# A change to a kernel

A Trainium2 kernel in raw Bass. Each change is traced through the code before it is run; then its result is given, and at the end why.

## The inputs

From the reference program:

~~~python
kernel_name = 'mk_seq_preln_d1_jaxref_r8_657a26'
~~~

The reference program's inputs, by name, type and shape:

~~~text
L0_attn_x: float32 [1, 2048, 128]
L0_attn_wq: float32 [128, 128]
L0_attn_bq: float32 [128]
L0_attn_wk: float32 [128, 128]
L0_attn_bk: float32 [128]
L0_attn_wv: float32 [128, 128]
L0_attn_bv: float32 [128]
L0_attn_wo: float32 [128, 128]
L0_attn_bo: float32 [128]
L0_attn_wqi: float32 [64, 128]
L0_attn_bqi: float32 [64]
L0_attn_wki: float32 [64, 128]
L0_attn_bki: float32 [64]
L0_ffn_ln1_w: float32 [128]
L0_ffn_ln1_b: float32 [128]
L0_ffn_w_qkv: float32 [128, 384]
L0_ffn_w_proj: float32 [128, 128]
L0_ffn_ln2_w: float32 [128]
L0_ffn_ln2_b: float32 [128]
L0_ffn_gate_w: float32 [128, 8]
L0_ffn_gate_b: float32 [8]
L0_ffn_w1: float32 [8, 128, 512]
L0_ffn_w2: float32 [8, 512, 128]
~~~

## The kernel

This version passes the check below. Parts that the changes do not touch are left out, as marked.

~~~python
from contextlib import ExitStack
import concourse.bass as bass
from concourse import mybir
F32 = mybir.dt.float32
BF16 = mybir.dt.bfloat16
I32 = mybir.dt.int32
ALU = mybir.AluOpType
ACT = mybir.ActivationFunctionType
AX_X = mybir.AxisListType.X
P = 128
S = 2048
D = 128
H = 16
DH = D // H
WORK = 64
ASSOC = S - WORK
TOPK = 64
IDX = 64
E = 8
HID = 4 * D
EPS = 1e-5
SCALE = float(DH) ** -0.5
QG = 512
GROUPS = S // QG
TPG = QG // P
TILES = S // P
PASSES = 2
PAIRS = H // 2
PPP = PAIRS // PASSES
STEPS = TILES * PPP
GSTEPS = PASSES * STEPS
SLOTS = 6
KQ = SLOTS * DH
KROWS = KQ + 3
VW = DH + 1
Q_PART = (0, 0, 0, 1, 1, 2)
K_PART = (0, 1, 2, 0, 1, 0)
BIG = 3.3895313892515355e38
TAKEN = -3.0e38
TIE = 2.0 ** -100
SHIFT = (0.0, 48.0)
LIMIT = (72.0, 116.0)
XROUND = 8
TOPK_OPS = 4 + 2 * XROUND + 1
def topk_step(k):
    return 24 + (k * 6) // 5
def build(nc, in_, out):
    ctx = ExitStack()
    with ctx:
        def sb(name, shape, dt):
            return ctx.enter_context(nc.sbuf_tensor(name, shape, dt))
        def ps(name, shape, dt):
            return ctx.enter_context(nc.psum_tensor(name, shape, dt))
        def sem(name):
            return ctx.enter_context(nc.semaphore(name))
        x = sb("x", [P, TILES, D], F32)
        xT = sb("xT", [P, S], F32)
        Qs = sb("Qs", [P, 2, S], BF16)
        Ks = sb("Ks", [P, 2, S], BF16)
        KA = sb("KA", [P, PAIRS, S], BF16)
        QA = sb("QA", [P, H, QG], BF16)
        VA = sb("VA", [P, TILES, H, VW], F32)
        Pb = sb("Pb", [P, 4, 2 * QG], F32)
        MT = sb("MT", [P, 2, TILES, QG], BF16)
        Mq = sb("Mq", [P, 2, S], BF16)
        sw = sb("sw", [P, ASSOC], F32)
        tie = sb("tie", [P, S], F32)
        kiT = sb("kiT", [IDX, S], F32)
        qiT = sb("qiT", [IDX, S], F32)
        OT = sb("OT", [P, PASSES, 2, QG], F32)
        msc = OT[0:H, 0, :, :]
        att = sb("att", [P, TPG, D], F32)
        attT = sb("attT", [P, QG], F32)
        Ms = sb("Ms", [H, 3, QG], BF16)
        mx = sb("mx", [P, TILES, H], F32)
        ngm = sb("ngm", [P, TILES, H], F32)
# ... lines 77 to 82 left out
        rt = sb("rt", [P, TILES], F32)
        mhalf = sb("mhalf", [P, TILES], F32)
        top8 = sb("top8", [P, 8], F32)
        rec = sb("rec", [P, 2, H], F32)
        kn = sb("kn", [H, GROUPS], F32)
        kd = sb("kd", [H, 2 + H], F32)
        fl = sb("fl", [P, 4], F32)
        fli = sb("fli", [1, 2], I32)
        ident = sb("ident", [P, P], F32)
        identb = sb("identb", [P, P], BF16)
        ones = sb("ones", [H, P], F32)
        hmask = sb("hmask", [P, H], F32)
# ... lines 95 to 120 left out
        lm = sb("lm", [P, TPG], F32)
        oh = sb("oh", [P, TPG, E], F32)
        acc = attT[:, :].rearrange("p (t d) -> p t d", d=D)
        Sp = ps("Sp", [P, 4, QG], F32)
        Po = ps("Po", [P, 2, QG], F32)
        X = ps("X", [P, 2, QG], F32)
        qd = [nc.dram_tensor(f"q_rows{a}", [D, SLOTS, S], BF16).ap() for a in range(2)]
        kd_ = [nc.dram_tensor(f"k_rows{a}", [D, SLOTS, S], BF16).ap() for a in range(2)]
        md = [nc.dram_tensor(f"shift_rows{a}", [3, H, S], BF16).ap() for a in range(2)]
# ... lines 130 to 133 left out
        s_id0 = sem("identity_zeroed")
        s_id = sem("identity_ready")
        s_init = sem("vector_init_done")
        s_var = sem("variance_ready")
        s_pow = sem("rsqrt_guess_ready")
        s_xg = sem("normalised_tiles_ready")
        s_xt_ps = sem("tiles_transposed")
# ... lines 141 to 166 left out
        s_flag = sem("flag_ready")
        s_qd = sem("q_rows_stored")
        s_kd = sem("k_rows_stored")
        s_md = sem("shift_rows_stored")
# ... lines 171 to 173 left out
        s_exp = sem("weights_exp_done")
# ... lines 175 to 181 left out
        s_res = sem("residual_added")
        s_idx_ps = sem("index_scores_ready")
        s_idx = sem("index_scores_copied")
        s_mq = sem("mask_ready")
        s_mt = [sem(f"mask_transposed{i}") for i in range(2)]
# ... lines 187 to 192 left out
        s_fin = sem("result_ready")
        s_out = sem("result_stored")
        s_chain = sem("vector_chain")
        block = ctx.enter_context(nc.Block())
        @block.sync
        def _(sp):
            for g in range(GROUPS):
# ... lines 200 to 215 left out
            def store_parts(a):
                for part, slots, dram, done in ((Ks, K_PART, kd_[a], s_kd), (Qs, Q_PART, qd[a], s_qd)):
                    sp.wait_ge(s_ks if part is Ks else s_qs, GROUPS * (a + 1))
                    for slot in range(SLOTS):
                        src = part[:, slots[slot], :] if slots[slot] < 2 else Lo[:, int(part is Ks), :]
                        sp.dma_start(dram[:, slot, :], src).then_inc(done, 16)
            def load_k(a):
                sp.wait_ge(s_kd, 16 * SLOTS * (a + 1))
                if a:
                    sp.wait_ge(s_qk, GROUPS * GSTEPS)
                else:
                    sp.wait_ge(s_init, 1)
                rows = kd_[a].rearrange("(j hx d) s n -> hx (d s) j n", hx=2, d=DH)
                for hx in range(2):
                    sp.dma_start(KA[64 * hx:64 * hx + KQ, :, :], rows[hx]).then_inc(s_ka, 16)
            def store_shifts(a):
                for g in range(GROUPS):
                    sp.wait_ge(s_ms, GROUPS * a + g + 1)
                    sp.dma_start(md[a].rearrange("s h n -> h s n")[:, :, g * QG:(g + 1) * QG], Ms[:, :, :]
                                 ).then_inc(s_md, 16)
            def load_q(G, hh):
                a, g = divmod(G, GROUPS)
                if g == 0 and hh == 0:
                    sp.wait_ge(s_qd, 16 * SLOTS * (a + 1))
                    sp.wait_ge(s_md, 16 * GROUPS * (a + 1))
                if 2 * G + hh >= 2:
                    sp.wait_ge(s_qk, STEPS * (2 * G + hh - 1))
                cols = slice(g * QG, (g + 1) * QG)
                rows = qd[a].rearrange("(j hx d) s n -> hx (d s) j n", hx=2, d=DH)
                shifts = md[a].rearrange("s (j hx) n -> hx s j n", hx=2)
                js = slice(hh * PPP, (hh + 1) * PPP)
                half = QA[:, :, :].rearrange("p (j hx) n -> p hx j n", hx=2)
                for hx in range(2):
                    sp.dma_start(half[64 * hx:64 * hx + KQ, hx, js, :], rows[hx][:, js, cols]).then_inc(s_qa[hh], 16)
                    sp.dma_start(half[64 * hx + KQ:64 * hx + KROWS, hx, js, :], shifts[hx][:, js, cols]
                                 ).then_inc(s_qa[hh], 16)
            def transpose_mask(t):
                sp.wait_ge(s_mq, t + 1)
                g, tt = divmod(t, TPG)
                if g >= 2 and tt == 0:
                    sp.wait_ge(s_qk, GSTEPS * (g - 1))
                sp.dma_start_transpose(MT[:, g % 2, :, tt * P:(tt + 1) * P], Mq[:, t % 2, :]
                                       ).then_inc(s_mt[t % 2], 16)
            store_parts(0)
            load_k(0)
            store_shifts(0)
            sp.wait_ge(s_win, TILES)
            for t in range(TPG):
                transpose_mask(t)
            load_q(0, 0)
            load_q(0, 1)
            for g in range(1, GROUPS):
                for t in range(TPG):
                    transpose_mask(g * TPG + t)
                load_q(g, 0)
                load_q(g, 1)
            store_parts(1)
            load_k(1)
            store_shifts(1)
            load_q(GROUPS, 0)
            load_q(GROUPS, 1)
            sp.wait_ge(s_win, 2 * TILES)
            for e in range(E):
                sp.dma_start(w1[:, e, :], in_["w1"][e]).then_inc(s_moe_w, 16)
                sp.dma_start(w2[:, e, :, :], in_["w2"][e].rearrange("(c p) d -> p c d", p=P)).then_inc(s_moe_w, 16)
            for G in range(GROUPS + 1, 2 * GROUPS):
                load_q(G, 0)
# ... lines 283 to 289 left out
        def _(pool):
            nc.gpsimd.memset(ident[:, :], 0.0).then_inc(s_id0, 1)
            nc.gpsimd.memset(identb[:, :], 0.0).then_inc(s_id0, 1)
            nc.gpsimd.memset(hmask[:, :], 1.0).then_inc(s_id0, 1)
            pool.wait_ge(s_id0, 3)
            for m in (ident, identb):
                nc.gpsimd.affine_select(out=m[:, :], in_=m[:, :], compare_op=ALU.not_equal, fill=1.0, base=0,
                                        pattern=[[-1, P]], channel_multiplier=1).then_inc(s_id, 1)
            nc.gpsimd.affine_select(out=hmask[:, :], in_=hmask[:, :], compare_op=ALU.is_ge, fill=0.0, base=0,
                                    pattern=[[-DH, H]], channel_multiplier=1).then_inc(s_id0, 1)
            pool.wait_ge(s_id0, 4)
            nc.gpsimd.affine_select(out=hmask[:, :], in_=hmask[:, :], compare_op=ALU.is_ge, fill=0.0, base=DH - 1,
                                    pattern=[[DH, H]], channel_multiplier=-1).then_inc(s_id, 1)
            nc.gpsimd.memset(mhalf[:, :], -0.5).then_inc(s_const, 1)
            nc.gpsimd.iota(tie[:, :].bitcast(I32), pattern=[[1, S]], base=1, channel_multiplier=0).then_inc(s_const, 1)
            nc.gpsimd.iota(rank[:, :].bitcast(I32), pattern=[[-1, E]], base=E, channel_multiplier=0
                           ).then_inc(s_const, 1)
            pool.wait_ge(s_const, 3)
            for n in range(4):
                pool.wait_ge(s_var, n + 1)
                nc.gpsimd.tensor_tensor(rs[:, :], ve[:, :], mhalf[:, :], ALU.pow).then_inc(s_pow, 1)
        @block.scalar
        def _(act):
            def prologue(a):
                for g in range(GROUPS):
                    G = GROUPS * a + g
                    cols = slice(g * QG, (g + 1) * QG)
                    act.wait_ge(s_xt_ps, G + 1)
                    if a == 0:
                        nc.scalar.activation(xT[:, cols], X[:, 0, :], ACT.Copy).then_inc(s_xT, 1)
# ... lines 320 to 328 left out
                    if a == 0:
                        act.wait_ge(s_i_ps, g + 1)
                        nc.scalar.activation(qiT[:, cols], Sp[0:IDX, 3, :], ACT.Identity, bias=colb[0:IDX, 2:3]
                                             ).then_inc(s_iT, 1)
                        nc.scalar.activation(kiT[:, cols], Po[0:IDX, 1, :], ACT.Identity, bias=colb[0:IDX, 3:4]
                                             ).then_inc(s_iT, 1)
            def attention(a):
                for G in range(GROUPS * a, GROUPS * (a + 1)):
                    for s in range(GSTEPS):
                        n = GSTEPS * G + s
                        act.wait_ge(s_qk, n + 1)
                        if n >= 4:
                            act.wait_ge(s_pv, (n - 4) // 2 + 1)
                        nc.scalar.activation(Pb[:, n % 4, :], Sp[:, 2 * (n % 2):2 * (n % 2) + 2, :], ACT.Exp
                                             ).then_inc(s_exp, 1)
            act.wait_ge(s_w, 16 * WEIGHT_LOADS)
            prologue(0)
            attention(0)
            prologue(1)
            attention(1)
            for g in range(GROUPS):
                G = 2 * GROUPS + g
                cols = slice(g * QG, (g + 1) * QG)
                act.wait_ge(s_xt_ps, G + 1)
                nc.scalar.activation(xT[:, cols], X[:, 0, :], ACT.Identity, scale=colb[:, 6:7], bias=colb[:, 7:8]
                                     ).then_inc(s_xT, 1)
# ... lines 355 to 362 left out
        def _(pe):
# ... lines 364 to 372 left out
            def prologue(a):
                if a:
                    pe.wait_ge(s_res, GROUPS)
                for g in range(GROUPS):
                    G = GROUPS * a + g
# ... lines 378 to 426 left out
                for g in range(GROUPS):
                    G = GROUPS * a + g
# ... lines 429 to 438 left out
            def index_chunk(t, c):
                i = 4 * t + c
                w = min(QG, ASSOC - c * QG)
                if i >= 2:
                    pe.wait_ge(s_idx, i - 1)
                mm(X[:, c % 2, 0:w], qiT[:, t * P:(t + 1) * P], kiT[:, c * QG:c * QG + w], start=True, stop=True
                   ).then_inc(s_idx_ps, 1)
            def scores(G, s):
                a = G // GROUPS
                n = GSTEPS * G + s
                hh, r = divmod(s, STEPS)
                kb, jj = divmod(r, PPP)
                j = hh * PPP + jj
                if r == 0:
                    pe.wait_ge(s_qa[hh], 64 * (G + 1))
                if n >= 2:
                    pe.wait_ge(s_exp, n - 1)
                for hx in range(2):
                    last = mm(Sp[:, 2 * (n % 2) + hx, :], KA[:, j, kb * P:(kb + 1) * P], QA[:, 2 * j + hx, :],
                              start=True, stop=(a == 1), skip_group_check=True)
                if a == 0:
                    for hx in range(2):
                        last = mm(Sp[:, 2 * (n % 2) + hx, :], identb[:, :], MT[:, G % 2, kb, :],
                                  start=False, stop=True, skip_group_check=True)
                last.then_inc(s_qk, 1)
            def weighted_values(G, s):
                n = GSTEPS * G + s
                hh, r = divmod(s, STEPS)
                kb, jj = divmod(r, PPP)
                q = jj // 2
                pe.wait_ge(s_exp, n + 1)
                if kb == 0 and 2 * G + hh >= 1:
                    pe.wait_ge(s_po, 2 * G + hh)
                for i in range(4):
                    h = hh * 8 + q * 4 + i
                    last = mm(Po[32 * i:32 * i + VW, q, :], VA[:, kb, h, :],
                              Pb[:, (n - 1 + i // 2) % 4, (i % 2) * QG:(i % 2 + 1) * QG],
                              start=(kb == 0), stop=(kb == TILES - 1), skip_group_check=True)
                last.then_inc(s_pv, 1)
            def tail_outputs(G):
                pe.wait_ge(s_po, 2 * (G + 1))
                for tt in range(TPG):
                    if tt >= 2:
                        pe.wait_ge(s_att, TPG * G + tt - 1)
                    for i in range(4):
                        last = nc.tensor.transpose(X[:, tt % 2, i * P:(i + 1) * P],
                                                   OT[:, i // 2, i % 2, tt * P:(tt + 1) * P], ident[:, :])
                    last.then_inc(s_ot_ps, 1)
# ... lines 487 to 497 left out
            def attention(a):
                pe.wait_ge(s_ka, 32 * (a + 1))
                for G in range(GROUPS * a, GROUPS * (a + 1)):
                    g = G % GROUPS
                    if a == 0:
                        for i in range(2):
                            pe.wait_ge(s_mt[i], 16 * 2 * (g + 1))
                    for s in range(GSTEPS):
                        scores(G, s)
                        if s % 2 and s > 1:
                            weighted_values(G, s - 2)
                        if g:
                            if s == 5:
                                if a == 0:
                                    pe.wait_ge(s_idx, 4 * TPG * min(g + 1, GROUPS))
                                tail_outputs(G - 1)
                            if s == 13:
                                tail_transpose(G - 1)
                            if s == 17:
                                tail_project(G - 1)
                        if a == 0 and g + 1 < GROUPS:
                            for k in range(TPG * TOPK_OPS):
                                if topk_step(k) == s and k % TOPK_OPS < 4:
                                    if k == 0 and g:
                                        pe.wait_ge(s_res, G)
                                    index_chunk((g + 1) * TPG + k // TOPK_OPS, k % TOPK_OPS)
                    weighted_values(G, GSTEPS - 1)
                G = GROUPS * (a + 1) - 1
                tail_outputs(G)
                tail_transpose(G)
                tail_project(G)
            pe.wait_ge(s_id, 3)
            pe.wait_ge(s_w, 16 * WEIGHT_LOADS)
            pe.wait_ge(s_init, 1)
            prologue(0)
            for t in range(TPG):
                for c in range(4):
                    index_chunk(t, c)
            pe.wait_ge(s_idx, 4 * TPG)
            attention(0)
            prologue(1)
            attention(1)
            pe.wait_ge(s_res, 2 * GROUPS)
            pe.wait_ge(s_moe_w, 32 * E)
            for g in range(GROUPS):
# ... lines 543 to 572 left out
        @block.vector
        def _(dve):
            v = nc.vector
            chained = [0]
            def link(ins):
                chained[0] += 1
                ins.then_inc(s_chain, 1)
                dve.wait_ge(s_chain, chained[0])
            def statistics(src, n):
                for t in range(TILES):
                    if n == 0 and t % TPG == 0:
                        dve.wait_ge(s_x[t // TPG], 16)
                    last = v.bn_stats(st[:, t, :], src[:, t, :])
                link(last)
                for t in range(TILES):
                    last = v.bn_aggr(mv[:, t, :], st[:, t, :])
                link(last)
                v.tensor_scalar(ve[:, :], mv[:, :, 1], EPS, None, ALU.add).then_inc(s_var, 1)
                dve.wait_ge(s_var, n + 1)
                dve.wait_ge(s_pow, n + 1)
                link(v.tensor_tensor(rt[:, :], rs[:, :], rs[:, :], ALU.mult))
                link(v.tensor_tensor(rt[:, :], rt[:, :], ve[:, :], ALU.mult))
                link(v.tensor_scalar(rt[:, :], rt[:, :], -0.5, 1.5, ALU.mult, ALU.add))
                link(v.tensor_tensor(rs[:, :], rs[:, :], rt[:, :], ALU.mult))
            def normalise(dst, src, t):
                return v.tensor_scalar(dst, src[:, t, :], mv[:, t, 0:1], rs[:, t:t + 1], ALU.subtract, ALU.mult)
# ... lines 599 to 601 left out
                for tt in range(TPG):
                    last = normalise(att[:, tt, :], src, (G % GROUPS) * TPG + tt)
                last.then_inc(s_xg, 1)
            def split(full, rest, high, middle, low):
                link(v.tensor_copy(high, full))
                link(v.tensor_tensor(rest, full, high, ALU.subtract))
                link(v.tensor_copy(middle, rest))
                return v.tensor_tensor(low, rest, middle, ALU.subtract)
            def prologue(a, src):
# ... lines 611 to 617 left out
                for g in range(GROUPS):
                    G = GROUPS * a + g
# ... lines 620 to 634 left out
                    dve.wait_ge(s_qf, G + 1)
                    split(qf, qr, Qs[:, 0, cols], Qs[:, 1, cols], Lo[:, 0, cols]).then_inc(s_qs, 1)
                    dve.wait_ge(s_kf, G + 1)
                    split(kf, kr, Ks[:, 0, cols], Ks[:, 1, cols], Lo[:, 1, cols]).then_inc(s_ks, 1)
                    dve.wait_ge(s_v_ps, G + 1)
                    vdst = VA[:, g * TPG:(g + 1) * TPG, :, 0:DH]
                    vsrc = Sp[:, 2, :].rearrange("p (t h d) -> p t h d", t=TPG, h=H)
                    if a == 0:
                        for tt in range(TPG):
# ... lines 644 to 680 left out
                for g in range(GROUPS):
                    G = GROUPS * a + g
                    dve.wait_ge(s_m_ps, G + 1)
                    if G:
                        dve.wait_ge(s_md, 16 * G)
                    link(v.tensor_copy(msc[:, 0, :], X[0:H, 1, :]))
                    split(msc[:, 0, :], msc[:, 1, :], Ms[:, 0, :], Ms[:, 1, :], Ms[:, 2, :]).then_inc(s_ms, 1)
                dve.wait_ge(s_ok_ps, a + 1)
                link(v.tensor_reduce(fl[0:1, 1:2], X[0:1, 1, 0:P], AX_X, ALU.min))
                v.tensor_copy(fli[0:1, a:a + 1], fl[0:1, 1:2]).then_inc(s_flag, 1)
            def select(t, k):
                w = sw[:, :]
                if k < 4:
                    i = 4 * t + k
                    n = min(QG, ASSOC - k * QG)
                    dve.wait_ge(s_idx_ps, i + 1)
                    if k == 0 and t:
                        dve.wait_ge(s_mq, t)
                    v.scalar_tensor_tensor(out=w[:, k * QG:k * QG + n], in0=X[:, k % 2, 0:n], scalar=0.0,
                                           in1=tie[:, k * QG:k * QG + n], op0=ALU.max, op1=ALU.add
                                           ).then_inc(s_idx, 1)
                    if k == 3:
                        dve.wait_ge(s_idx, i + 1)
                elif k < TOPK_OPS - 1:
                    if k % 2 == 0:
                        link(v.max(top8[:, :], w))
                    else:
                        link(v.match_replace(w, top8[:, :], w, TAKEN))
                else:
                    if t >= 2:
                        dve.wait_ge(s_mt[t % 2], 16 * (t // 2))
                    v.tensor_scalar(Mq[:, t % 2, 0:ASSOC], w, TAKEN, -BIG, ALU.is_gt, ALU.mult).then_inc(s_mq, 1)
            def copy_outputs(G, hh):
                dve.wait_ge(s_pv, (GSTEPS * G + STEPS * (hh + 1)) // 2)
                if G and hh == 0:
                    dve.wait_ge(s_ot_ps, TPG * G)
                v.tensor_copy(OT[:, hh, :, :], Po[:, :, :]).then_inc(s_po, 1)
            def tail_normalise(G):
                for tt in range(TPG):
                    n = TPG * G + tt
                    dve.wait_ge(s_ot_ps, n + 1)
                    o = X[:, tt % 2, :].rearrange("p (h c) -> p h c", h=H)
                    link(v.reciprocal(rec[:, tt % 2, :], o[:, :, DH]))
                    v.tensor_tensor(att[:, tt, :].rearrange("p (h d) -> p h d", h=H), o[:, :, 0:DH],
                                    rec[:, tt % 2, :].unsqueeze(2).to_broadcast([P, H, DH]), ALU.mult
                                    ).then_inc(s_att, 1)
# ... lines 727 to 729 left out
            def tail_residual(G):
                a, g = divmod(G, GROUPS)
                dve.wait_ge(s_wo_ps, G + 1)
                res = (x if a == 0 else y)[:, g * TPG:(g + 1) * TPG, :]
                o = X[:, 1, :].rearrange("p (t d) -> p t d", d=D)
                if a == 0:
                    link(v.tensor_tensor(acc[:, :, :], o, bo[:, :].unsqueeze(1).to_broadcast([P, TPG, D]), ALU.add))
                    v.tensor_tensor(res, res, acc[:, :, :], ALU.add).then_inc(s_res, 1)
                else:
                    v.tensor_tensor(res, res, o, ALU.add).then_inc(s_res, 1)
            def attention(a):
                for G in range(GROUPS * a, GROUPS * (a + 1)):
                    g = G % GROUPS
                    for s in range(GSTEPS):
                        if g:
                            if s == 7:
                                tail_normalise(G - 1)
                            if s == 15:
                                tail_copy(G - 1)
                            if s == 20:
                                tail_residual(G - 1)
                        if a == 0 and g + 1 < GROUPS:
                            for k in range(TPG * TOPK_OPS):
                                if topk_step(k) == s:
                                    select((g + 1) * TPG + k // TOPK_OPS, k % TOPK_OPS)
                        if s == STEPS + 1:
                            copy_outputs(G, 0)
                    copy_outputs(G, 1)
                tail_normalise(G)
                tail_copy(G)
                tail_residual(G)
            link(v.memset(KA[:, :, :], 1.0))
            v.memset(VA[:, :, :, :], 1.0)
            v.memset(QA[:, :, :], 0.0)
            v.memset(ones[:, :], 1.0)
            v.memset(Po[:, :, :], 0.0).then_inc(s_init, 1)
            dve.wait_ge(s_init, 1)
            statistics(x, 0)
            dve.wait_ge(s_const, 3)
# ... lines 769 to 774 left out
            dve.wait_ge(s_kd, 16 * SLOTS)
            link(v.memset(Mq[:, :, ASSOC:S], 0.0))
            for t in range(TPG):
                for k in range(TOPK_OPS):
                    select(t, k)
            attention(0)
            dve.wait_ge(s_res, GROUPS)
            statistics(x, 1)
            for t in range(TILES):
                last = normalise(y[:, t, :], x, t)
            link(last)
            statistics(y, 2)
            prologue(1, y)
            attention(1)
            dve.wait_ge(s_res, 2 * GROUPS)
            statistics(y, 3)
            dve.wait_ge(s_attT_ps, 2 * GROUPS)
            tiles_for_transpose(y, 2 * GROUPS)
            for g in range(GROUPS):
                G = 2 * GROUPS + g
# ... lines 795 to 819 left out
WEIGHT_LOADS = 22
def kernel(**inputs):
# ... lines 822 to 838 left out
    in_ = {n: nc.dram_tensor(f"in_{n}", a.shape, mybir.dt.from_np(a.dtype), kind="ExternalInput").ap()
           for n, a in given.items()}
    out = nc.dram_tensor("out", (1, S, D), F32, kind="ExternalOutput").ap()
# ... lines 842 to 845 left out
~~~

## The check

Each version is built for the chip and then run in the instruction-level simulator with its race detector on. The run must end, and the outputs must be finite and agree with the reference within bounds. A version can fail by a data race, a semaphore race, a deadlock, NaN or inf, wrong values, a read of memory that it has not written, or a refusal by the build. The simulator fills memory that was never written with NaN and refuses most reads of bytes that still belong to an earlier tile.

## Change 1, to the kernel above

~~~diff
--- before.py
+++ after.py
@@ -35,15 +35,30 @@
 VW = DH + 1
 Q_PART = (0, 0, 0, 1, 1, 2)
 K_PART = (0, 1, 2, 0, 1, 0)
-BIG = 3.3895313892515355e38
+MASK = 2.0 ** 117
 TAKEN = -3.0e38
+KEPT = 3.0e38
+STRIPES = 64
 TIE = 2.0 ** -100
 SHIFT = (0.0, 48.0)
 LIMIT = (72.0, 116.0)
-XROUND = 8
-TOPK_OPS = 4 + 2 * XROUND + 1
-def topk_step(k):
-    return 24 + (k * 6) // 5
+ROUNDS = TOPK // 8
+COPIES = -(-ASSOC // QG)
+PIECES = COPIES + STRIPES // 8 + ROUNDS + 1
+FIRST_PIECE = 22
+def piece_at(s):
+    k = s - FIRST_PIECE
+    return divmod(k, PIECES) if 0 <= k < TPG * PIECES else None
+def count_at(s):
+    k = s - 6 - FIRST_PIECE
+    return k // PIECES if 0 <= k < TPG * PIECES and k % PIECES == PIECES - 1 else None
+CHECK_STEP = 114
+CAREFUL_STEP = 121
+def masked_on_vector(g, s):
+    return s % 2 == 0 and (s % 8 != 6 or g == GROUPS - 1)
+MASKED_BEFORE = [[sum(masked_on_vector(g, i) for i in range(s)) for s in range(GSTEPS + 1)] for g in range(GROUPS)]
+def vector_masks(g, s):
+    return sum(MASKED_BEFORE[i][GSTEPS] for i in range(g)) + MASKED_BEFORE[g][s]
 def build(nc, in_, out):
     ctx = ExitStack()
     with ctx:
@@ -68,7 +83,7 @@
         kiT = sb("kiT", [IDX, S], F32)
         qiT = sb("qiT", [IDX, S], F32)
         OT = sb("OT", [P, PASSES, 2, QG], F32)
-        msc = OT[0:H, 0, :, :]
+        msc = sw[0:H, 0:2 * QG].rearrange("p (a n) -> p a n", a=2)
         att = sb("att", [P, TPG, D], F32)
         attT = sb("attT", [P, QG], F32)
         Ms = sb("Ms", [H, 3, QG], BF16)
@@ -83,11 +98,14 @@
         rt = sb("rt", [P, TILES], F32)
         mhalf = sb("mhalf", [P, TILES], F32)
         top8 = sb("top8", [P, 8], F32)
+        cand = sb("cand", [P, STRIPES * 8], F32)
+        cnt = sb("cnt", [P, TILES], F32)
+        cm = sb("cm", [P, 4], F32)
         rec = sb("rec", [P, 2, H], F32)
         kn = sb("kn", [H, GROUPS], F32)
         kd = sb("kd", [H, 2 + H], F32)
         fl = sb("fl", [P, 4], F32)
-        fli = sb("fli", [1, 2], I32)
+        fli = sb("fli", [1, GROUPS + 1], I32)
         ident = sb("ident", [P, P], F32)
         identb = sb("identb", [P, P], BF16)
         ones = sb("ones", [H, P], F32)
@@ -121,6 +139,8 @@
         lm = sb("lm", [P, TPG], F32)
         oh = sb("oh", [P, TPG, E], F32)
         acc = attT[:, :].rearrange("p (t d) -> p t d", d=D)
+        qm = attT[:, :].bitcast(BF16)[:, 0:2 * P].rearrange("p (a n) -> p a n", a=2)
+        cs = att[:, :, :].rearrange("p t d -> p (t d)")
         Sp = ps("Sp", [P, 4, QG], F32)
         Po = ps("Po", [P, 2, QG], F32)
         X = ps("X", [P, 2, QG], F32)
@@ -134,6 +154,7 @@
         s_id0 = sem("identity_zeroed")
         s_id = sem("identity_ready")
         s_init = sem("vector_init_done")
+        s_ones = sem("operands_filled")
         s_var = sem("variance_ready")
         s_pow = sem("rsqrt_guess_ready")
         s_xg = sem("normalised_tiles_ready")
@@ -193,6 +214,28 @@
         s_fin = sem("result_ready")
         s_out = sem("result_stored")
         s_chain = sem("vector_chain")
+        s_vm = sem("weights_masked")
+        s_cnt = sem("selection_counted")
+        s_cok = sem("counts_checked")
+        s_cok_ps = sem("counts_transposed")
+        s_cflag = sem("count_flag_ready")
+        class Careful:
+            def __init__(self, n):
+                self.idx_ps = sem(f"c{n}_index_scores_ready")
+                self.idx = sem(f"c{n}_index_scores_copied")
+                self.mq = sem(f"c{n}_mask_ready")
+                self.mt = sem(f"c{n}_mask_transposed")
+                self.q = sem(f"c{n}_head_q_ready")
+                self.sc = sem(f"c{n}_scores_ready")
+                self.add = sem(f"c{n}_scores_masked")
+                self.red = sem(f"c{n}_chunk_max_taken")
+                self.mx = sem(f"c{n}_head_max_taken")
+                self.ngm = sem(f"c{n}_shift_ready")
+                self.m_ps = sem(f"c{n}_shift_transposed")
+                self.ms = sem(f"c{n}_shift_parts_ready")
+                self.md = sem(f"c{n}_shift_rows_stored")
+                self.chain = sem(f"c{n}_vector_chain")
+        care = [Careful(n) for n in range(GROUPS + 1)]
         block = ctx.enter_context(nc.Block())
         @block.sync
         def _(sp):
@@ -224,7 +267,7 @@
                 if a:
                     sp.wait_ge(s_qk, GROUPS * GSTEPS)
                 else:
-                    sp.wait_ge(s_init, 1)
+                    sp.wait_ge(s_ones, 4)
                 rows = kd_[a].rearrange("(j hx d) s n -> hx (d s) j n", hx=2, d=DH)
                 for hx in range(2):
                     sp.dma_start(KA[64 * hx:64 * hx + KQ, :, :], rows[hx]).then_inc(s_ka, 16)
@@ -250,28 +293,51 @@
                     sp.dma_start(half[64 * hx + KQ:64 * hx + KROWS, hx, js, :], shifts[hx][:, js, cols]
                                  ).then_inc(s_qa[hh], 16)
             def transpose_mask(t):
-                sp.wait_ge(s_mq, t + 1)
+                sp.wait_ge(s_cnt, t + 1)
                 g, tt = divmod(t, TPG)
                 if g >= 2 and tt == 0:
                     sp.wait_ge(s_qk, GSTEPS * (g - 1))
+                    sp.wait_ge(s_vm, vector_masks(g - 2, GSTEPS))
                 sp.dma_start_transpose(MT[:, g % 2, :, tt * P:(tt + 1) * P], Mq[:, t % 2, :]
                                        ).then_inc(s_mt[t % 2], 16)
+            def careful(a, groups, c):
+                if a == 0:
+                    g = groups[0]
+                    for i in range(2):
+                        sp.wait_ge(s_mt[i], 16 * 2 * (g + 1))
+                    for tt in range(TPG):
+                        sp.wait_ge(c.mq, tt + 1)
+                        sp.dma_start_transpose(MT[:, g % 2, :, tt * P:(tt + 1) * P], Mq[:, tt % 2, :]
+                                               ).then_inc(c.mt, 16)
+                        sp.wait_ge(c.mt, 16 * (tt + 1))
+                for i, g in enumerate(groups):
+                    sp.wait_ge(c.ms, i + 1)
+                    sp.dma_start(md[a].rearrange("s h n -> h s n")[:, :, g * QG:(g + 1) * QG], Ms[:, :, :]
+                                 ).then_inc(c.md, 16)
+                    sp.wait_ge(c.md, 16 * (i + 1))
             store_parts(0)
             load_k(0)
             store_shifts(0)
             sp.wait_ge(s_win, TILES)
-            for t in range(TPG):
-                transpose_mask(t)
-            load_q(0, 0)
-            load_q(0, 1)
-            for g in range(1, GROUPS):
+            for g in range(GROUPS):
                 for t in range(TPG):
                     transpose_mask(g * TPG + t)
+                sp.wait_ge(s_cflag, g + 1)
+                fine = sp.value_load(fli[0:1, g:g + 1], min_val=0, max_val=1)
+                with sp.If(fine == 0):
+                    if g == 0:
+                        sp.wait_ge(s_md, 16 * GROUPS)
+                    careful(0, [g], care[g])
                 load_q(g, 0)
                 load_q(g, 1)
             store_parts(1)
             load_k(1)
             store_shifts(1)
+            sp.wait_ge(s_flag, 2)
+            fine = sp.value_load(fli[0:1, GROUPS:GROUPS + 1], min_val=0, max_val=1)
+            with sp.If(fine == 0):
+                sp.wait_ge(s_md, 16 * 2 * GROUPS)
+                careful(1, list(range(GROUPS)), care[GROUPS])
             load_q(GROUPS, 0)
             load_q(GROUPS, 1)
             sp.wait_ge(s_win, 2 * TILES)
@@ -308,6 +374,14 @@
             for n in range(4):
                 pool.wait_ge(s_var, n + 1)
                 nc.gpsimd.tensor_tensor(rs[:, :], ve[:, :], mhalf[:, :], ALU.pow).then_inc(s_pow, 1)
+                if n == 0:
+                    nc.gpsimd.memset(VA[:, :, :, :], 1.0).then_inc(s_ones, 1)
+                    pool.wait_ge(s_ones, 1)
+                    nc.gpsimd.memset(KA[32:64, :, :], 1.0).then_inc(s_ones, 1)
+                    pool.wait_ge(s_ones, 2)
+                    nc.gpsimd.memset(KA[96:128, :, :], 1.0).then_inc(s_ones, 1)
+                    pool.wait_ge(s_ones, 3)
+                    nc.gpsimd.memset(QA[:, :, :], 0.0).then_inc(s_ones, 1)
         @block.scalar
         def _(act):
             def prologue(a):
@@ -332,9 +406,15 @@
                                              ).then_inc(s_iT, 1)
                         nc.scalar.activation(kiT[:, cols], Po[0:IDX, 1, :], ACT.Identity, bias=colb[0:IDX, 3:4]
                                              ).then_inc(s_iT, 1)
+            def count(t):
+                act.wait_ge(s_mq, t + 1)
+                m = Mq[:, t % 2, 0:ASSOC]
+                nc.scalar.activation(m, m, ACT.Identity, accum_out=cnt[:, t:t + 1]).then_inc(s_cnt, 1)
             def attention(a):
                 for G in range(GROUPS * a, GROUPS * (a + 1)):
                     for s in range(GSTEPS):
+                        if a == 0 and G + 1 < GROUPS and count_at(s) is not None:
+                            count((G + 1) * TPG + count_at(s))
                         n = GSTEPS * G + s
                         act.wait_ge(s_qk, n + 1)
                         if n >= 4:
@@ -343,6 +423,8 @@
                                              ).then_inc(s_exp, 1)
             act.wait_ge(s_w, 16 * WEIGHT_LOADS)
             prologue(0)
+            for t in range(TPG):
+                count(t)
             attention(0)
             prologue(1)
             attention(1)
@@ -443,20 +525,64 @@
                     pe.wait_ge(s_idx, i - 1)
                 mm(X[:, c % 2, 0:w], qiT[:, t * P:(t + 1) * P], kiT[:, c * QG:c * QG + w], start=True, stop=True
                    ).then_inc(s_idx_ps, 1)
+            def check_counts(g):
+                pe.wait_ge(s_cok, g + 1)
+                nc.tensor.transpose(X[0:1, 1, 0:P], fl[:, 2:3], ident[:, :]).then_inc(s_cok_ps, 1)
+            def exact_max(i, t, c):
+                with pe.Fori(0, H) as h:
+                    pe.wait_ge(c.q, h + (i * H + 1))
+                    for ch in range(4):
+                        if ch >= 2:
+                            pe.wait_ge(c.red, h * 4 + (4 * i * H + ch - 1))
+                        for n, (qp, kp) in enumerate(((0, 0), (0, 1), (1, 0))):
+                            last = mm(X[:, ch % 2, :], qm[:, qp, :], Ks[:, kp, ch * QG:(ch + 1) * QG],
+                                      start=(n == 0), stop=(n == 2), skip_group_check=True)
+                        last.then_inc(c.sc, 1)
+            def careful(a, groups, c):
+                for i, g in enumerate(groups):
+                    for tt in range(TPG):
+                        t = g * TPG + tt
+                        if a == 0:
+                            for ch in range(COPIES):
+                                w = min(QG, ASSOC - ch * QG)
+                                if ch >= 2:
+                                    pe.wait_ge(c.idx, COPIES * tt + ch - 1)
+                                elif tt:
+                                    pe.wait_ge(c.mx, H * tt)
+                                mm(X[:, ch % 2, 0:w], qiT[:, t * P:(t + 1) * P], kiT[:, ch * QG:ch * QG + w],
+                                   start=True, stop=True).then_inc(c.idx_ps, 1)
+                            pe.wait_ge(c.idx, COPIES * (tt + 1))
+                        exact_max(TPG * i + tt, t, c)
+                    pe.wait_ge(c.ngm, i + 1)
+                    if i:
+                        pe.wait_ge(c.ms, i)
+                    for tt in range(TPG):
+                        last = nc.tensor.transpose(X[0:H, 1, tt * P:(tt + 1) * P], ngm[:, g * TPG + tt, :],
+                                                   ident[:, :])
+                    last.then_inc(c.m_ps, 1)
+                pe.wait_ge(c.ms, len(groups))
+                if a == 0:
+                    pe.wait_ge(c.mt, 16 * TPG)
+            def care_for(g):
+                pe.wait_ge(s_cflag, g + 1)
+                fine = pe.value_load(fli[0:1, g:g + 1], min_val=0, max_val=1)
+                with pe.If(fine == 0):
+                    careful(0, [g], care[g])
             def scores(G, s):
                 a = G // GROUPS
                 n = GSTEPS * G + s
                 hh, r = divmod(s, STEPS)
                 kb, jj = divmod(r, PPP)
                 j = hh * PPP + jj
+                masks = a == 0 and not masked_on_vector(G, s)
                 if r == 0:
                     pe.wait_ge(s_qa[hh], 64 * (G + 1))
                 if n >= 2:
                     pe.wait_ge(s_exp, n - 1)
                 for hx in range(2):
                     last = mm(Sp[:, 2 * (n % 2) + hx, :], KA[:, j, kb * P:(kb + 1) * P], QA[:, 2 * j + hx, :],
-                              start=True, stop=(a == 1), skip_group_check=True)
-                if a == 0:
+                              start=True, stop=not masks, skip_group_check=True)
+                if masks:
                     for hx in range(2):
                         last = mm(Sp[:, 2 * (n % 2) + hx, :], identb[:, :], MT[:, G % 2, kb, :],
                                   start=False, stop=True, skip_group_check=True)
@@ -467,6 +593,8 @@
                 kb, jj = divmod(r, PPP)
                 q = jj // 2
                 pe.wait_ge(s_exp, n + 1)
+                if G < GROUPS and masked_on_vector(G, s - 1):
+                    pe.wait_ge(s_vm, vector_masks(G, s))
                 if kb == 0 and 2 * G + hh >= 1:
                     pe.wait_ge(s_po, 2 * G + hh)
                 for i in range(4):
@@ -507,7 +635,7 @@
                         if s % 2 and s > 1:
                             weighted_values(G, s - 2)
                         if g:
-                            if s == 5:
+                            if s == 7:
                                 if a == 0:
                                     pe.wait_ge(s_idx, 4 * TPG * min(g + 1, GROUPS))
                                 tail_outputs(G - 1)
@@ -516,11 +644,14 @@
                             if s == 17:
                                 tail_project(G - 1)
                         if a == 0 and g + 1 < GROUPS:
-                            for k in range(TPG * TOPK_OPS):
-                                if topk_step(k) == s and k % TOPK_OPS < 4:
-                                    if k == 0 and g:
-                                        pe.wait_ge(s_res, G)
-                                    index_chunk((g + 1) * TPG + k // TOPK_OPS, k % TOPK_OPS)
+                            if s == FIRST_PIECE and g:
+                                pe.wait_ge(s_res, G)
+                            if piece_at(s) and piece_at(s)[1] < COPIES:
+                                index_chunk((g + 1) * TPG + piece_at(s)[0], piece_at(s)[1])
+                            if s == CHECK_STEP + 2:
+                                check_counts(g + 1)
+                            if s == CAREFUL_STEP:
+                                care_for(g + 1)
                     weighted_values(G, GSTEPS - 1)
                 G = GROUPS * (a + 1) - 1
                 tail_outputs(G)
@@ -534,8 +665,13 @@
                 for c in range(4):
                     index_chunk(t, c)
             pe.wait_ge(s_idx, 4 * TPG)
+            check_counts(0)
+            care_for(0)
             attention(0)
             prologue(1)
+            fine = pe.value_load(fli[0:1, GROUPS:GROUPS + 1], min_val=0, max_val=1)
+            with pe.If(fine == 0):
+                careful(1, list(range(GROUPS)), care[GROUPS])
             attention(1)
             pe.wait_ge(s_res, 2 * GROUPS)
             pe.wait_ge(s_moe_w, 32 * E)
@@ -573,11 +709,14 @@
         @block.vector
         def _(dve):
             v = nc.vector
-            chained = [0]
-            def link(ins):
-                chained[0] += 1
-                ins.then_inc(s_chain, 1)
-                dve.wait_ge(s_chain, chained[0])
+            def chain(done):
+                count = [0]
+                def link(ins):
+                    count[0] += 1
+                    ins.then_inc(done, 1)
+                    dve.wait_ge(done, count[0])
+                return link
+            link = chain(s_chain)
             def statistics(src, n):
                 for t in range(TILES):
                     if n == 0 and t % TPG == 0:
@@ -602,7 +741,7 @@
                 for tt in range(TPG):
                     last = normalise(att[:, tt, :], src, (G % GROUPS) * TPG + tt)
                 last.then_inc(s_xg, 1)
-            def split(full, rest, high, middle, low):
+            def split(full, rest, high, middle, low, link=link):
                 link(v.tensor_copy(high, full))
                 link(v.tensor_tensor(rest, full, high, ALU.subtract))
                 link(v.tensor_copy(middle, rest))
@@ -637,6 +776,7 @@
                     dve.wait_ge(s_kf, G + 1)
                     split(kf, kr, Ks[:, 0, cols], Ks[:, 1, cols], Lo[:, 1, cols]).then_inc(s_ks, 1)
                     dve.wait_ge(s_v_ps, G + 1)
+                    dve.wait_ge(s_ones, 1)
                     vdst = VA[:, g * TPG:(g + 1) * TPG, :, 0:DH]
                     vsrc = Sp[:, 2, :].rearrange("p (t h d) -> p t h d", t=TPG, h=H)
                     if a == 0:
@@ -687,29 +827,109 @@
                     split(msc[:, 0, :], msc[:, 1, :], Ms[:, 0, :], Ms[:, 1, :], Ms[:, 2, :]).then_inc(s_ms, 1)
                 dve.wait_ge(s_ok_ps, a + 1)
                 link(v.tensor_reduce(fl[0:1, 1:2], X[0:1, 1, 0:P], AX_X, ALU.min))
-                v.tensor_copy(fli[0:1, a:a + 1], fl[0:1, 1:2]).then_inc(s_flag, 1)
+                v.tensor_copy(fli[0:1, GROUPS:GROUPS + 1], fl[0:1, 1:2]).then_inc(s_flag, 1)
+                dve.wait_ge(s_flag, a + 1)
+            def copy_index_scores(k):
+                n = min(QG, ASSOC - k * QG)
+                return v.scalar_tensor_tensor(out=sw[:, k * QG:k * QG + n], in0=X[:, k % 2, 0:n], scalar=0.0,
+                                              in1=tie[:, k * QG:k * QG + n], op0=ALU.max, op1=ALU.add)
+            def write_mask(t, threshold):
+                return v.tensor_scalar(Mq[:, t % 2, 0:ASSOC], sw[:, :], threshold, -MASK, ALU.is_le, ALU.mult)
             def select(t, k):
-                w = sw[:, :]
-                if k < 4:
-                    i = 4 * t + k
-                    n = min(QG, ASSOC - k * QG)
+                if k < COPIES:
+                    i = COPIES * t + k
                     dve.wait_ge(s_idx_ps, i + 1)
                     if k == 0 and t:
                         dve.wait_ge(s_mq, t)
-                    v.scalar_tensor_tensor(out=w[:, k * QG:k * QG + n], in0=X[:, k % 2, 0:n], scalar=0.0,
-                                           in1=tie[:, k * QG:k * QG + n], op0=ALU.max, op1=ALU.add
-                                           ).then_inc(s_idx, 1)
-                    if k == 3:
+                    copy_index_scores(k).then_inc(s_idx, 1)
+                    if k == COPIES - 1:
                         dve.wait_ge(s_idx, i + 1)
-                elif k < TOPK_OPS - 1:
-                    if k % 2 == 0:
-                        link(v.max(top8[:, :], w))
-                    else:
-                        link(v.match_replace(w, top8[:, :], w, TAKEN))
+                elif k < COPIES + STRIPES // 8:
+                    for i in range(8 * (k - COPIES), 8 * (k - COPIES) + 8):
+                        last = v.max(cand[:, 8 * i:8 * i + 8], sw[:, i:ASSOC:STRIPES])
+                    if k == COPIES + STRIPES // 8 - 1:
+                        link(last)
+                elif k < PIECES - 2:
+                    link(v.max(top8[:, :], cand[:, :]))
+                    link(v.match_replace(cand[:, :], top8[:, :], cand[:, :], TAKEN))
+                elif k == PIECES - 2:
+                    link(v.max(top8[:, :], cand[:, :]))
+                    link(v.match_replace(sw[:, :], top8[:, :], sw[:, :], KEPT))
                 else:
                     if t >= 2:
                         dve.wait_ge(s_mt[t % 2], 16 * (t // 2))
-                    v.tensor_scalar(Mq[:, t % 2, 0:ASSOC], w, TAKEN, -BIG, ALU.is_gt, ALU.mult).then_inc(s_mq, 1)
+                    write_mask(t, top8[:, 7:8]).then_inc(s_mq, 1)
+            def check_counts(g):
+                dve.wait_ge(s_cnt, TPG * (g + 1))
+                link(v.tensor_scalar(cm[:, :], cnt[:, g * TPG:(g + 1) * TPG], -MASK * (ASSOC - TOPK), None,
+                                     ALU.is_equal))
+                v.tensor_reduce(fl[:, 2:3], cm[:, :], AX_X, ALU.min).then_inc(s_cok, 1)
+            def flag_group(g):
+                dve.wait_ge(s_cok_ps, g + 1)
+                link(v.tensor_reduce(fl[0:1, 3:4], X[0:1, 1, 0:P], AX_X, ALU.min))
+                v.tensor_tensor(fli[0:1, g:g + 1], fl[0:1, 3:4], fl[0:1, 1:2], ALU.min).then_inc(s_cflag, 1)
+            def care_for(g):
+                dve.wait_ge(s_cflag, g + 1)
+                fine = dve.value_load(fli[0:1, g:g + 1], min_val=0, max_val=1)
+                with dve.If(fine == 0):
+                    careful(0, [g], care[g])
+            def exact_max(a, i, t, c):
+                with dve.Fori(0, H) as h:
+                    v.tensor_scalar(qm, Qs[:, :, t * P:(t + 1) * P], hmask[:, bass.ds(h, 1)], None, ALU.mult
+                                    ).then_inc(c.q, 1)
+                    for ch in range(4):
+                        dve.wait_ge(c.sc, h * 4 + (4 * i * H + ch + 1))
+                        if a == 0:
+                            v.tensor_tensor(cs, X[:, ch % 2, :], Mq[:, t % 2, ch * QG:(ch + 1) * QG], ALU.add
+                                            ).then_inc(c.add, 1)
+                            dve.wait_ge(c.add, h * 4 + (4 * i * H + ch + 1))
+                            v.tensor_reduce(cm[:, ch:ch + 1], cs, AX_X, ALU.max).then_inc(c.red, 1)
+                        else:
+                            v.tensor_reduce(cm[:, ch:ch + 1], X[:, ch % 2, :], AX_X, ALU.max).then_inc(c.red, 1)
+                        dve.wait_ge(c.red, h * 4 + (4 * i * H + ch + 1))
+                    v.tensor_reduce(mx[:, t, bass.ds(h, 1)], cm[:, :], AX_X, ALU.max).then_inc(c.mx, 1)
+                    dve.wait_ge(c.mx, h + (i * H + 1))
+            def careful(a, groups, c):
+                follow = chain(c.chain)
+                for i, g in enumerate(groups):
+                    for tt in range(TPG):
+                        t = g * TPG + tt
+                        if a == 0:
+                            for k in range(COPIES):
+                                dve.wait_ge(c.idx_ps, COPIES * tt + k + 1)
+                                copy_index_scores(k).then_inc(c.idx, 1)
+                            dve.wait_ge(c.idx, COPIES * (tt + 1))
+                            for _ in range(ROUNDS):
+                                follow(v.max(top8[:, :], sw[:, :]))
+                                follow(v.match_replace(sw[:, :], top8[:, :], sw[:, :], TAKEN))
+                            for buf in range(2):
+                                dve.wait_ge(s_mt[buf], 16 * 2 * (g + 1))
+                            if tt >= 2:
+                                dve.wait_ge(c.mt, 16 * (tt - 1))
+                            follow(v.tensor_scalar(Mq[:, tt % 2, 0:ASSOC], sw[:, :], TAKEN, -MASK, ALU.is_gt,
+                                                   ALU.mult))
+                            v.tensor_copy(cm[:, 0:1], cm[:, 0:1]).then_inc(c.mq, 1)
+                            dve.wait_ge(c.mq, tt + 1)
+                        exact_max(a, TPG * i + tt, t, c)
+                    part = slice(g * TPG, (g + 1) * TPG)
+                    v.tensor_scalar(ngm[:, part, :], mx[:, part, :], -1.0, -SHIFT[a], ALU.mult, ALU.add
+                                    ).then_inc(c.ngm, 1)
+                    dve.wait_ge(c.m_ps, i + 1)
+                    if i:
+                        dve.wait_ge(c.md, 16 * i)
+                    follow(v.tensor_copy(msc[:, 0, :], X[0:H, 1, :]))
+                    split(msc[:, 0, :], msc[:, 1, :], Ms[:, 0, :], Ms[:, 1, :], Ms[:, 2, :], follow
+                          ).then_inc(c.ms, 1)
+                if a == 0:
+                    dve.wait_ge(c.mt, 16 * TPG)
+                dve.wait_ge(c.md, 16 * len(groups))
+            def mask_weights(G, s):
+                n = GSTEPS * G + s
+                kb = s % STEPS // PPP
+                w = Pb[:, n % 4, :].rearrange("p (b n) -> p b n", b=2)
+                dve.wait_ge(s_exp, n + 1)
+                v.scalar_tensor_tensor(out=w, in0=MT[:, G % 2, kb, :].unsqueeze(1).to_broadcast([P, 2, QG]),
+                                       scalar=MASK, in1=w, op0=ALU.add, op1=ALU.min).then_inc(s_vm, 1)
             def copy_outputs(G, hh):
                 dve.wait_ge(s_pv, (GSTEPS * G + STEPS * (hh + 1)) // 2)
                 if G and hh == 0:
@@ -740,7 +960,11 @@
             def attention(a):
                 for G in range(GROUPS * a, GROUPS * (a + 1)):
                     g = G % GROUPS
+                    for i in range(2 if a == 0 else 0):
+                        dve.wait_ge(s_mt[i], 16 * 2 * (g + 1))
                     for s in range(GSTEPS):
+                        if a == 0 and masked_on_vector(g, s):
+                            mask_weights(G, s)
                         if g:
                             if s == 7:
                                 tail_normalise(G - 1)
@@ -749,18 +973,20 @@
                             if s == 20:
                                 tail_residual(G - 1)
                         if a == 0 and g + 1 < GROUPS:
-                            for k in range(TPG * TOPK_OPS):
-                                if topk_step(k) == s:
-                                    select((g + 1) * TPG + k // TOPK_OPS, k % TOPK_OPS)
+                            if piece_at(s):
+                                select((g + 1) * TPG + piece_at(s)[0], piece_at(s)[1])
+                            if s == CHECK_STEP:
+                                check_counts(g + 1)
+                            if s == CHECK_STEP + 4:
+                                flag_group(g + 1)
+                            if s == CAREFUL_STEP:
+                                care_for(g + 1)
                         if s == STEPS + 1:
                             copy_outputs(G, 0)
                     copy_outputs(G, 1)
                 tail_normalise(G)
                 tail_copy(G)
                 tail_residual(G)
-            link(v.memset(KA[:, :, :], 1.0))
-            v.memset(VA[:, :, :, :], 1.0)
-            v.memset(QA[:, :, :], 0.0)
             v.memset(ones[:, :], 1.0)
             v.memset(Po[:, :, :], 0.0).then_inc(s_init, 1)
             dve.wait_ge(s_init, 1)
@@ -775,8 +1001,11 @@
             dve.wait_ge(s_kd, 16 * SLOTS)
             link(v.memset(Mq[:, :, ASSOC:S], 0.0))
             for t in range(TPG):
-                for k in range(TOPK_OPS):
+                for k in range(PIECES):
                     select(t, k)
+            check_counts(0)
+            flag_group(0)
+            care_for(0)
             attention(0)
             dve.wait_ge(s_res, GROUPS)
             statistics(x, 1)
@@ -785,6 +1014,9 @@
             link(last)
             statistics(y, 2)
             prologue(1, y)
+            fine = dve.value_load(fli[0:1, GROUPS:GROUPS + 1], min_val=0, max_val=1)
+            with dve.If(fine == 0):
+                careful(1, list(range(GROUPS)), care[GROUPS])
             attention(1)
             dve.wait_ge(s_res, 2 * GROUPS)
             statistics(y, 3)
~~~

### Trace

**1. Hunks in order.**
- Constants: BIG becomes MASK = 2^117. STRIPES = 64, ROUNDS = 8, COPIES = 4 and PIECES = 4+8+8+1 = 21, plus the schedule helpers and `masked_on_vector`.
- Buffers: `msc` moves from OT to `sw`. New are `cand` (2048 B), `cnt` (64 B) and `cm` (16 B), and `fli` grows to 5 ints. `qm` aliases attT and `cs` aliases att.
- Semaphores: s_ones, s_vm, s_cnt, s_cok, s_cok_ps, s_cflag, and 5×14 in `care`.
- sync: load_k waits s_ones 4. transpose_mask waits s_cnt and s_vm. Conditional `careful` paths are added.
- gpsimd: takes over the memsets of VA, KA and QA.
- scalar: `count(t)` runs over Mq into cnt.
- tensor: check_counts into X bank 1, care_for, fewer mask matmuls, an s_vm wait, tail_outputs at step 7.
- vector: new top-k, mask_weights, flag_group, careful; the KA/VA/QA memsets are removed.

**2. Moved memsets.** Is every byte of KA, VA and QA written before use? The DMA writes KA rows 0:48 and 64:112; GpSimd writes 32:64 and 96:128, so all 128 rows are covered and rows 48..50 hold 1.0. The overlap at 32:48 and 96:112 must take the DMA last, and `sp.wait_ge(s_ones, 4)` holds it back. The Pool waits 1, 2, 3 between memsets, so 4 means all are done. The QA fill is the fourth, and load_q follows load_k on SP. For VA, `dve.wait_ge(s_ones, 1)` precedes the value writes. s_init still follows the `ones` and Po fills. Closed.

**3. Selection arithmetic.** Pieces 0..3 copy, 4..11 take 64 stripes, 12..18 are seven rounds on cand, 19 is the eighth, 20 writes the mask. `sw[:, i:ASSOC:STRIPES]` has 1984/64 = 31 elements, enough for a top 8. cand has 512 values, all written before piece 12, and piece 11 links its last max. Round eight replaces its eight values in sw with 3.0e38, so `is_le top8[:,7:8]` marks exactly what lies outside the 64. If one stripe holds more than eight winners, the threshold falls and the count differs from 1920, which the flag detects.

**4. Count.** The sum is 1920·2^117 = 1.875·2^127, finite and exact in fp32; even 1984·2^117 stays below 2^128. -2^117 is exact in bf16. ACT rewrites Mq in place after s_mq, and the transpose waits s_cnt. DVE rewrites that Mq half after `s_mt[t % 2]` reaches 16*(t//2), which lies behind the count. No race here.

**5. Vector masking.** With MT = 0, min(2^117, w) is w; with MT = -2^117, min(0, w) is 0. That equals the former exp of a masked score. PE skips the mask matmuls exactly where `masked_on_vector` holds, and `stop=not masks` agrees. For s = 3, weighted_values(1) reads Pb of steps 0 and 1 and waits vector_masks(G,1), which includes step 0. For step 7, in groups 0..2, step 6 is masked by PE and no wait is needed. ACT reuses a Pb slot after s_pv of its pair, hence after the mask. MT is overwritten at g>=2 only after s_qk and `s_vm` of group g-2. DVE reads MT after s_mt 32*(g+1). Order is complete.

**6. Deadlock between DVE, ACT and PE?** mask_weights(0) needs exp(0) only. exp(4) needs the pair 0,1, issued by PE at s = 3, which needs mask 0. At s = 7, PE blocks in tail_outputs for s_att; DVE reaches tail_normalise after mask 6 at most, and scores(6) is already issued. At 17 PE waits for the copy DVE makes at 15, behind mask 14. At 22 PE waits s_res; DVE's residual at 20 needs exp(20) and PE's step 17. At 65, copy_outputs(G,0) needs weighted_values(63), which needs mask 62, already done. At the group's end PE's weighted_values(127) needs at most mask 126. No cycle.

**7. Count schedule.** Mask pieces fall at s = 42, 63, 84, 105; counts at 48, 69, 90, 111. At 105 DVE has had exp(104), and ACT blocks only before exp(111). DVE checks at 114, PE transposes at 116, DVE flags at 118, and both branch at 121, below 128. In group 1, tile 10's mask at s = 84 needs transpose 8. SP gets there after load_q(1,1), which waits s_qk 128, and after s_vm of group 0; both are met by then. Group 0 runs straight through: selects, ACT counts, check, flag.

**8. X bank 1.** Could check_counts' transpose meet a reader? It waits s_cok, which DVE raises after its last copy of index scores from X. The next writes to bank 1 follow `pe.wait_ge(s_cflag, g + 1)`, raised after DVE's read. fl[:,2] is rewritten only after s_cok_ps. Closed.

**9. PE's last value_load.** After prologue(1), PE loads `fli[0:1, GROUPS:GROUPS + 1]` with no printed wait on s_flag. Is it ordered? The end of PE's prologue is left out. In the passing code index_chunk(0,1) overwrites X bank 1 with no printed wait, while DVE's reduce for the flag reads that bank; with the race detector passing, a hidden wait must follow that read, and s_flag is the natural semaphore. This is inferred rather than seen. SP and DVE wait s_flag 2 visibly.

**10. Aliases and space.** msc in sw is written in the prologue; select writes sw later on the same engine, after the s_flag wait. In prologue(1) the selects are over. The total cannot be formed because declarations are left out; growth is about 2.1 KiB.

**11. Careful path.** If data takes it: the banks follow c.idx, c.red and c.mx; qm is rewritten after c.red of four chunks; Mq tt>=2 waits c.mt 16*(tt-1); t%2 equals tt%2. PE waits c.ngm, DVE c.m_ps, SP c.ms, and load_q follows c.md. att and attT are free at step 121, past tail_residual at 20. The counts for h=15, i=0, ch=3 give 64 on both sides. Consistent.

**12. Weighing.** No printed line gives a fault. The riskiest new access is DVE's in-place write of Pb between exp and the value matmuls, closed by `pe.wait_ge(s_vm, vector_masks(G, s))`. The residual risk is PE's load of the flag behind hidden lines, and unseen space. The forecast is a pass.

Verdict before the run: it passes the check (chance of passing: 79 in 100).

### Result

The version passed the check.

## Why change 1 passed

A near version failed with a data race:

~~~text
RaceCondition: Serialization hazard (Pool instruction with Q7 core 2 writing SBUF partitions 32-47 then Pool instruction with Q7 core 0 writing SBUF partitions 32-47): the earlier instruction is Pool instruction #17 and engine Pool is only synchronized with Pool instructions through #15 when the current instruction issues; two Q7 cores both reading, or both writing, the same 16 SBUF partitions at the same time can corrupt data and hang the Pool engine (seen on trn2 hardware). Make the Pool engine wait for the earlier instruction's completion before it issues the current one.
Earlier instruction:
[cut]
~~~

From that version to this one:

~~~diff
--- before.py
+++ after.py
@@ -377,6 +377,9 @@
                 if n == 0:
                     nc.gpsimd.memset(VA[:, :, :, :], 1.0).then_inc(s_ones, 1)
+                    pool.wait_ge(s_ones, 1)
                     nc.gpsimd.memset(KA[32:64, :, :], 1.0).then_inc(s_ones, 1)
+                    pool.wait_ge(s_ones, 2)
                     nc.gpsimd.memset(KA[96:128, :, :], 1.0).then_inc(s_ones, 1)
+                    pool.wait_ge(s_ones, 3)
                     nc.gpsimd.memset(QA[:, :, :], 0.0).then_inc(s_ones, 1)
         @block.scalar
@@ -633,5 +636,5 @@
                             weighted_values(G, s - 2)
                         if g:
-                            if s == 5:
+                            if s == 7:
                                 if a == 0:
                                     pe.wait_ge(s_idx, 4 * TPG * min(g + 1, GROUPS))
~~~

The weakest place is the fill work moved to GpSimd. Its memsets start at different partitions. `VA[:, :, :, :]` starts at 0, so Q7 core 2 serves partitions 32-47; `KA[32:64, :, :]` starts at 32, so core 0 serves them.

The skill's GPSIMD page says consecutive Pool instructions are no barrier between cores. The checker's message supplies the deciding rule: two cores both writing the same 16 partitions at the same time can corrupt data and hang the engine, seen on trn2. That the tensors differ does not help.

The near version lacked `pool.wait_ge(s_ones, 1)`, 2 and 3. Its message names core 2, then core 0, on 32-47. The second fits only `KA[32:64, :, :]`; the first is likely the VA memset just before it, since the instruction text is cut. The added wait for 1 holds that KA memset until VA has completed.

The wait for 2 completes the first KA memset before `KA[96:128, :, :]`, and 3 completes that one before QA, whose start-0 map gives 96-111 to core 6 instead of core 0. Versions lacking only one wait were not run. Before the change these memsets were on the vector engine, which has no Q7 cores. The simulator pass alone settles nothing about the chip.

The trace in hindsight. Step 2 reached the deciding lines, but read "The Pool waits 1, 2, 3 between memsets" only as making 4 a full count; it missed the Q7 core overlap, and step 12 ranked the Pb masking as the riskiest access.

Step 6 is false in "needs weighted_values(63), which needs mask 62": 62 % 8 is 6, so DVE masks that step only in group 3; in groups 0 to 2 PE does. The same slip is in "behind mask 14": 14 % 8 is also 6, so in groups 1 and 2 the last DVE mask before that copy is 12. No cycle follows either way.

Step 9 guessed at a left-out s_flag wait; the pass reports no race there but does not show the line. Step 6's claim about the copy at 15 rests on left-out tail_copy. The pass settles step 10's space doubt. Whether the careful path of step 11 ran is not shown.

To carry over. When fills move to GpSimd, compare the start partitions of neighbouring Pool instructions: if different starts put two Q7 cores on the same 16 partitions, check for a wait on the earlier completion, even when the tensors are different.
